# A change to a kernel

A Trainium2 kernel in Tile for eight cores. Each change is traced through the code before it is run; then its result is given, and at the end why.

## The inputs

From the reference program:

~~~python
kernel_name = 'mk_macaron_d1_jaxref_r4_429858'
_drawn_inputs = setup_float32
def setup_float32(seed: int=0):
    np.random.seed(seed)
    _w = jnp.asarray
    def _L0_attn_setup():
        import jax, jax.numpy as jnp
        import numpy as np
        def _sin_rpe(Lq, d_model, dtype):
            inv_freq = 1.0 / 10000.0 ** (jnp.arange(0, d_model, 2, dtype=jnp.float32) / d_model)
            pos = jnp.arange(-(Lq - 1), Lq, dtype=jnp.float32)
            ang = pos[:, None] * inv_freq[None, :]
            emb = jnp.zeros((2 * Lq - 1, d_model), dtype=jnp.float32)
            emb = emb.at[:, 0::2].set(jnp.sin(ang)).at[:, 1::2].set(jnp.cos(ang))
            return emb.astype(dtype)
        def _rel_shift(x):
            B, H, Lq, Lr = x.shape
            xp = jnp.concatenate([jnp.zeros((B, H, Lq, 1), x.dtype), x], axis=-1)
            xp = xp.reshape(B, H, Lr + 1, Lq)
            return xp[:, :, 1:].reshape(B, H, Lq, Lr)[..., Lr - Lq:]
        key = jax.random.key(0)
        ks = jax.random.split(key, 7)
        B, Lq, D, H = (1, 512, 256, 16)
        d_head = D // H
        s = 0.02
        return {'w': jax.random.normal(ks[0], (B, Lq, D), jnp.float32), 'Wq': jax.random.normal(ks[1], (D, D), jnp.float32) * s, 'Wk': jax.random.normal(ks[2], (D, D), jnp.float32) * s, 'Wv': jax.random.normal(ks[3], (D, D), jnp.float32) * s, 'Wr': jax.random.normal(ks[4], (D, D), jnp.float32) * s, 'u_bias': jax.random.normal(ks[5], (H, d_head), jnp.float32) * 0.02, 'v_bias': jax.random.normal(ks[6], (H, d_head), jnp.float32) * 0.02}
    _L0_attn_in = _L0_attn_setup()
    def _L0_ffn_setup():
        import jax, jax.numpy as jnp
        import numpy as np
        TOP_K = 2
        key = jax.random.key(0)
        k1, k2, k3, k4 = jax.random.split(key, 4)
        B_, S, D = (4, 2048, 256)
        E, R = (8, 16)
        x = jax.random.normal(k1, (B_, S, D), dtype=jnp.float32)
        Wg = jax.random.normal(k2, (D, E), dtype=jnp.float32) * 0.02
        A = jax.random.normal(k3, (E, D, R), dtype=jnp.float32) * 0.02
        Bm = jax.random.normal(k4, (E, R, D), dtype=jnp.float32) * 0.02
        return {'x': x, 'Wg': Wg, 'A': A, 'B': Bm}
    _L0_ffn_in = _L0_ffn_setup()
    _d = {'L0_attn_w': _L0_attn_in['w'], 'L0_attn_Wq': _L0_attn_in['Wq'], 'L0_attn_Wk': _L0_attn_in['Wk'], 'L0_attn_Wv': _L0_attn_in['Wv'], 'L0_attn_Wr': _L0_attn_in['Wr'], 'L0_attn_u_bias': _L0_attn_in['u_bias'], 'L0_attn_v_bias': _L0_attn_in['v_bias'], 'L0_ffn_Wg': _L0_ffn_in['Wg'], 'L0_ffn_A': _L0_ffn_in['A'], 'L0_ffn_B': _L0_ffn_in['B']}
    _x0 = _d['L0_attn_w']
    _d['L0_attn_w'] = jax.random.normal(jax.random.fold_in(jax.random.key(0), 1), (2, 2048, 256), dtype=_x0.dtype)
    del _x0
    return _d
def setup_float32(seed=0):
    import zlib
    import numpy as np
    out = dict(_drawn_inputs(seed))
    spreads = {}
    factors = {'L0_attn_Wq': 8.0,
     'L0_attn_Wk': 8.0,
     'L0_attn_Wv': 7.583,
     'L0_attn_Wr': 8.0,
     'L0_attn_u_bias': 8.0,
     'L0_attn_v_bias': 8.0,
     'L0_ffn_Wg': 3.617,
     'L0_ffn_A': 3.114,
     'L0_ffn_B': 3.123}
    for name, (base, spread) in spreads.items():
        noise = np.random.default_rng([zlib.crc32(name.encode()), seed]).standard_normal(out[name].shape)
        drawn = base * np.exp(spread * noise) if base else spread * noise
        out[name] = jnp.asarray(drawn.astype(out[name].dtype))
    for name, factor in factors.items():
        out[name] = (out[name] * factor).astype(out[name].dtype)
    return out
def setup_inputs():
    return {k: jnp.asarray(v).astype(jnp.bfloat16) for k, v in setup_float32(0).items()}
~~~

## The kernel

This version passes the check below.

~~~python
import numpy as np
import ml_dtypes
import concourse.bass as bass
from concourse import mybir
from concourse.kernels.custom_comms.mesh import tile_mesh_allgather_device, tile_mesh_alltoall_device
F32 = mybir.dt.float32
BF16 = mybir.dt.bfloat16
F16 = mybir.dt.float16
U8 = mybir.dt.uint8
AF = mybir.ActivationFunctionType
ALU = mybir.AluOpType
AX = mybir.AxisListType
PSUM = bass.MemoryType.PSUM
GROUPS = [list(range(8))]
L = 2048
D = 256
NF = 64
CH = 512
WIN = 1024
RANK = 111
SHIFT = 2.76
def input_shard_spec():
    eight = ("core_a", "core_b", "hbm")
    return {
        "L0_attn_Wq": (eight, None),
        "L0_attn_Wk": (eight, None),
        "L0_attn_Wv": (eight, None),
        "L0_attn_Wr": (eight, None),
        "L0_attn_u_bias": (eight, None),
        "L0_attn_v_bias": (eight, None),
    }
def _bf(a):
    return np.ascontiguousarray(a, dtype=np.float64).astype(np.float32).astype(ml_dtypes.bfloat16)
def _hf(a):
    return np.ascontiguousarray(a, dtype=np.float64).astype(np.float16)
def _tables():
    om = 1.0 / 10000.0 ** (np.arange(0, D, 2) / D)
    nh, ng, ext = 52, 12, 1.2
    step = 2 * np.pi / ((L + CH) * ext)
    nu = np.concatenate([om[:nh], (np.arange(ng) + 0.5) * step])
    def phi(y):
        return np.concatenate([np.sin(np.outer(y, nu)), np.cos(np.outer(y, nu))], 1)
    def emb(p):
        e = np.zeros((len(p), D))
        a = np.outer(p, om)
        e[:, 0::2] = np.sin(a)
        e[:, 1::2] = np.cos(a)
        return e
    dm = np.zeros((D, 8, 2 * NF))
    for ic in range(4):
        i0 = ic * CH
        for v in range(2):
            y = np.arange(-CH, i0 + CH + 1) if v == 0 else np.arange(i0 - CH, L)
            off = (L - 1 - i0) if v == 0 else (-i0 - 1 - L)
            p = phi(y)
            e = emb(y + off)
            lam = 1e-10 * len(y)
            dm[:, ic * 2 + v, :] = np.linalg.solve(p.T @ p + lam * np.eye(2 * NF), p.T @ e).T
    dm = dm.reshape(2, 128, 8, 128).transpose(1, 0, 2, 3)
    m = np.arange(WIN)
    ph = [phi(w * WIN + m) for w in range(2)]
    u, s, _ = np.linalg.svd(np.concatenate(ph, 1), full_matrices=False)
    u = u[:, :RANK] * np.sqrt(WIN)
    kb = np.zeros((128, 4, WIN))
    vt = np.zeros((128, 4, 2, 128))
    for g in range(4):
        rows = np.array([r for r in range(128) if not 32 * g <= r < 32 * g + 17])
        kb[rows, g, :] = u.T
        kb[32 * g + 16, g, :] = 1.0
        for w in range(2):
            vt[:, g, w, rows] = (u.T @ ph[w] / WIN).T
    l = np.arange(CH)
    tab = np.zeros((128, 2, CH))
    tab[:, 0] = np.concatenate([np.cos(np.outer(nu, l))] * 2, 0)
    tab[:, 1] = np.concatenate([np.sin(np.outer(nu, l))] * 2, 0)
    jj = np.arange(128)
    ident = np.eye(128)
    masks = np.zeros((128, 4, 128), np.uint8)
    masks[:] = (jj[:, None] >= jj[None, :])[:, None, :]
    rl = emb(np.array([-float(L)])).reshape(2, 128).T
    return _hf(dm), _hf(kb), _hf(vt), _hf(tab), _bf(ident), masks, _hf(rl)
class _Kernel:
    def __init__(self, tc, ins, out):
        self.tc, self.nc, self.ins, self.out = tc, tc.nc, ins, out
    def run(self):
        tc, nc = self.tc, self.nc
        from contextlib import ExitStack
        with ExitStack() as st:
            self.cp = st.enter_context(tc.tile_pool(name="const", bufs=1))
            self.wp = st.enter_context(tc.tile_pool(name="work", bufs=2))
            self.load()
            self.sa = st.enter_context(tc.tile_pool(name="sa", bufs=2, space=PSUM))
            self.mp = st.enter_context(tc.tile_pool(name="misc", bufs=4, space=PSUM))
            self.qa, self.dg, self.have = {}, {}, set()
            E = mybir.EngineType
            self.loaded = False
            self.queries, self.keys = set(), set()
            with tc.manual_schedule(engines={E.PE}):
                for _ in self.ffn1(0):
                    pass
                self.weights()
                self.second = self.ffn1(1)
                for _ in range(5):
                    next(self.second)
                self.rest = self.qkv(0)
                while next(self.rest) != "ready":
                    pass
                for _ in self.prep(0, (0,)):
                    if len(self.keys) < 4:
                        next(self.rest)
            self.loaded = True
            self.ptp = st.enter_context(tc.tile_pool(name="pt", bufs=18))
            with tc.manual_schedule(engines={E.PE, E.Activation, E.DVE}):
                self.attention()
            self.guard()
    def misc(self, shape, dt=F32, name="m"):
        return self.mp.tile(shape, dt, name=name, tag="m")
    def load(self):
        nc, cp, ins = self.nc, self.cp, self.ins
        dm, kb, vt, tab, ident, masks, rl = _tables()
        def const(name, arr, dt, eng):
            d = nc.inline_tensor(arr, name=name)
            t = cp.tile(list(arr.shape), dt, name="c_" + name)
            eng.dma_start(out=t[:], in_=d[:])
            return t
        pid = nc.sync.partition_id()
        self.xb = cp.tile([128, 4, 256], BF16, name="xb")
        xv = ins["L0_attn_w"].flatten_outer_dims().rearrange("(t c p) d -> c p t d", t=4, c=8)
        nc.sync.dma_start(out=self.xb[:], in_=xv[bass.ds(pid, 1)].rearrange("c p t d -> (c p) t d"))
        self.ident = const("ident", ident, BF16, nc.scalar)
        self.idh = cp.tile([128, 128], F16, name="idh")
        nc.vector.tensor_copy(self.idh[:], self.ident[:])
        self.ga = cp.tile([128, 2, 136], BF16, name="ga")
        self.gah = cp.tile([128, 2, 136], F16, name="gah")
        self.bmh = cp.tile([128, 256], F16, name="bmh")
        nc.scalar.dma_start(out=self.ga[:, :, 0:8], in_=ins["L0_ffn_Wg"].rearrange("(h p) e -> p h e", p=128))
        for h in range(2):
            nc.scalar.dma_start(
                out=self.ga[:, h, 8:136].rearrange("p (e r) -> p e r", e=8),
                in_=ins["L0_ffn_A"][:, h * 128 : (h + 1) * 128, :].rearrange("e p r -> p e r"),
            )
        self.bm = cp.tile([128, 256], BF16, name="bm")
        nc.scalar.dma_start(out=self.bm[:], in_=ins["L0_ffn_B"].rearrange("e r d -> (e r) d"))
        nc.scalar.copy(self.gah[:], self.ga[:])
        nc.scalar.copy(self.bmh[:], self.bm[:])
        self.wst = cp.tile([128, 256], BF16, name="wst")
        for k, n in enumerate(("L0_attn_Wq", "L0_attn_Wk", "L0_attn_Wv", "L0_attn_Wr")):
            nc.sync.dma_start(out=self.wst[32 * k : 32 * k + 32, :], in_=ins[n])
        self.ub = cp.tile([128, 1], BF16, name="ub")
        self.vb = cp.tile([128, 1], BF16, name="vb")
        nc.gpsimd.memset(self.ub[:], 0.0)
        nc.gpsimd.memset(self.vb[:], 0.0)
        for g in range(4):
            for t, n in ((self.ub, "L0_attn_u_bias"), (self.vb, "L0_attn_v_bias")):
                nc.sync.dma_start(out=t[32 * g : 32 * g + 16, :], in_=ins[n][g % 2].unsqueeze(1))
        self.dm = const("dm", dm, F16, nc.sync)
        self.vt = const("vt", vt, F16, nc.sync)
        self.tab = const("tab", tab, F16, nc.sync)
        self.masks = const("masks", masks, U8, nc.sync)
        self.rl = const("rl", rl, F16, nc.scalar)
        self.rlm = cp.tile([128, 2], F16, name="rlm")
        self.sd = cp.tile([128, 2, 16, 2], F16, name="sd")
        self.vb32 = cp.tile([128, 1], F32, name="vb32")
        self.ub32 = cp.tile([128, 1], F32, name="ub32")
        self.kaug = cp.tile([128, 4, L], F16, name="kaug")
        kbd = nc.inline_tensor(kb, name="kb")
        for g in range(4):
            for w in range(2):
                nc.sync.dma_start(out=self.kaug[:, g, w * WIN : (w + 1) * WIN], in_=kbd[:, g, :])
        self.half = cp.tile([128, 4], F32, name="half")
        nc.gpsimd.memset(self.half[:], -0.5)
        self.hmask = cp.tile([128, 2], F16, name="hmask")
        nc.gpsimd.memset(self.hmask[:], 0.0)
        self.blk = cp.tile([128, 128], BF16, name="blk")
        nc.gpsimd.memset(self.blk[:], 0.0)
        self.pick = cp.tile([128, 64], F16, name="pick")
        nc.gpsimd.memset(self.pick[:], 0.0)
        for g in range(4):
            r = slice(32 * g, 32 * g + 32)
            nc.gpsimd.memset(self.hmask[r, g % 2 : g % 2 + 1], 1.0)
            nc.gpsimd.memset(self.blk[r, r], 1.0)
            nc.gpsimd.memset(self.pick[r, 32 * (g % 2) + 16 : 32 * (g % 2) + 17], -SHIFT / (16 * CH))
        self.sel = cp.tile([128, 64], F16, name="sel")
        self.wt = cp.tile([128, 2, 4, 2, 32], F16, name="wt")
        nc.gpsimd.memset(self.wt[:], 0.0)
        self.vw = cp.tile([128, 2, 32], F16, name="vw")
        self.wrp = cp.tile([128, 8, 2, 128], F16, name="wrp")
        self.qu = cp.tile([128, L], F16, name="qu")
        self.qv = cp.tile([128, L + 2], F16, name="qv")
        nc.gpsimd.memset(self.qv[:, L : L + 2], 0.0)
        self.v = cp.tile([128, 2, 16, 2, 32], BF16, name="v")
        nc.vector.memset(self.v[:], 0.0)
        nc.vector.memset(self.v[:, :, :, :, 16:17], 1.0)
        self.fold = cp.tile([128, 32], BF16, name="fold")
        for g in range(4):
            r = slice(32 * g, 32 * g + 32)
            nc.vector.tensor_copy(self.fold[r, :], self.ident[r, r])
        self.x1 = cp.tile([128, 4, 256], F32, name="x1")
        self.every = [cp.tile([128, 8, 2, 2, 128], F16, name=f"every{b}") for b in range(2)]
        self.sums = cp.tile([128, 16, 4], F32, name="sums")
        width = [32, 32, 32, 34]
        self.send = [cp.tile([128, 8, width[t]], BF16, name=f"send{t}") for t in range(4)]
        self.recv = [cp.tile([128, 8, width[t]], BF16, name=f"recv{t}") for t in range(4)]
        self.y = [cp.tile([128, 1, 256], BF16, name=f"y{t}") for t in range(4)]
        self.all = [cp.tile([128, 8, 256], BF16, name=f"all{t}") for t in range(4)]
    def weights(self):
        nc = self.nc
        for h in range(2):
            ps = self.misc([128, 128], BF16, name="wtp")
            nc.tensor.transpose(ps[:], self.wst[:, h * 128 : h * 128 + 128], self.ident[:])
            nc.scalar.copy(self.wt[:, h, :, :, 0:16], ps[:].rearrange("p (w a b) -> p w a b", w=4, a=2))
            nc.scalar.copy(self.vw[:, h, :], ps[:, 64:96])
        for k in range(2):
            ps = self.misc([128, 512], name="wrps")
            for b in range(2):
                for h in range(2):
                    nc.tensor.matmul(
                        ps[64 * b : 64 * b + 64, :],
                        self.wt[:, h, 3, :, :].rearrange("p a b -> p (a b)"),
                        self.dm[:, h, 4 * k : 4 * k + 4, :].rearrange("p a b -> p (a b)"),
                        start=(h == 0),
                        stop=(h == 1),
                    )
            pv = ps[:].rearrange("p (a b) -> p a b", a=4)
            ks = slice(4 * k, 4 * k + 4)
            nc.scalar.copy(self.wrp[:, ks, 0, :], pv)
            nc.scalar.copy(self.wrp[:, ks, 1, 0:NF], pv[:, :, NF:])
            nc.scalar.mul(self.wrp[:, ks, 1, NF:], pv[:, :, 0:NF], -1.0)
        ps = self.misc([128, 1], name="rlps")
        for b in range(2):
            for h in range(2):
                nc.tensor.matmul(
                    ps[64 * b : 64 * b + 64, :],
                    self.wt[:, h, 3, :, :].rearrange("p a b -> p (a b)"),
                    self.rl[:, h : h + 1],
                    start=(h == 0),
                    stop=(h == 1),
                )
        rls = self.wp.tile([128, 1], F32, name="rls")
        nc.vector.tensor_copy(rls[:], ps[:])
        nc.vector.tensor_scalar(self.rlm[:], self.hmask[:], rls[:], None, ALU.mult)
        nc.vector.tensor_copy(self.vb32[:], self.vb[:])
        nc.vector.tensor_copy(self.ub32[:], self.ub[:])
    def norm(self, x, T, put):
        nc, wp = self.nc, self.wp
        st = wp.tile([128, T, 6], F32, name="st", tag=f"st{T}")
        mv = wp.tile([128, T, 2], F32, name="mv", tag=f"mv{T}")
        for t in range(T):
            nc.vector.bn_stats(st[:, t, :], x[:, t, :])
        for t in range(T):
            nc.vector.bn_aggr(mv[:, t, :], st[:, t, :])
        ve = wp.tile([128, T], F32, name="ve", tag=f"ve{T}")
        rs = wp.tile([128, T], F32, name="rs", tag=f"rs{T}")
        nc.vector.tensor_scalar(ve[:], mv[:, :, 1], 1e-5, None, ALU.add)
        nc.gpsimd.tensor_tensor(rs[:], ve[:], self.half[:, 0:T], ALU.pow)
        yield
        if self.loaded:
            yield
        xs = wp.tile([128, T, 256], F16, name="xs", tag=f"xs{T}")
        for t in range(T):
            nc.vector.tensor_scalar(xs[:, t, :], x[:, t, :], mv[:, t, 0:1], rs[:, t : t + 1], ALU.subtract, ALU.mult)
        yield
        ps = self.misc([128, 2, T, 128], F16, name="nps")
        for h in range(2):
            for t in range(T):
                nc.tensor.transpose(ps[:, h, t, :], xs[:, t, h * 128 : h * 128 + 128], self.idh[:])
        put(ps)
        yield
    def ffn(self, x, T, xout):
        nc, wp = self.nc, self.wp
        xt = wp.tile([128, 2, T, 128], F16, name="xt", tag=f"xt{T}")
        yield from self.norm(x, T, lambda ps: nc.vector.tensor_copy(xt[:], ps[:]))
        hp = self.misc([128, T, 136], name="hp")
        for t in range(T):
            for h in range(2):
                nc.tensor.matmul(hp[:, t, :], xt[:, h, t, :], self.gah[:, h, :], start=(h == 0), stop=(h == 1))
        hs = wp.tile([128, T, 136], F32, name="hs", tag=f"hs{T}")
        nc.vector.tensor_copy(hs[:], hp[:])
        lg = hs[:, :, 0:8]
        tp = wp.tile([128, T, 8], F32, name="tp", tag=f"tp{T}")
        for t in range(T):
            nc.vector.max(tp[:, t, :], lg[:, t, :])
        sm = wp.tile([128, T, 1], F32, name="sm", tag=f"sm{T}")
        nc.vector.tensor_tensor(sm[:], tp[:, :, 0:1], tp[:, :, 1:2], ALU.add)
        z = wp.tile([128, T, 8], F32, name="z", tag=f"z{T}")
        nc.vector.scalar_tensor_tensor(z[:], lg, -2.0, sm[:].to_broadcast([128, T, 8]), ALU.mult, ALU.add)
        nc.vector.tensor_scalar(z[:], z[:], 80.0, None, ALU.min)
        yield
        e = wp.tile([128, T, 8], F32, name="e", tag=f"e{T}")
        nc.scalar.activation(e[:], z[:], AF.Exp)
        mk = wp.tile([128, T, 8], F32, name="mk", tag=f"mk{T}")
        nc.vector.tensor_tensor(mk[:], lg, tp[:, :, 1:2].to_broadcast([128, T, 8]), ALU.is_ge)
        yield
        nc.vector.tensor_scalar(e[:], e[:], 1.0, None, ALU.add)
        nc.vector.reciprocal(e[:], e[:])
        cw = wp.tile([128, T, 8, 1], F32, name="cw", tag=f"cw{T}")
        nc.vector.tensor_tensor(cw[:, :, :, 0], mk[:], e[:], ALU.mult)
        hw = wp.tile([128, T, 8, 16], F16, name="hw", tag=f"hw{T}")
        nc.vector.tensor_tensor(
            hw[:], hs[:, :, 8:136].rearrange("p t (e r) -> p t e r", e=8), cw[:].to_broadcast([128, T, 8, 16]), ALU.mult
        )
        yield
        tps = self.misc([128, T, 128], F16, name="tps")
        for t in range(T):
            nc.tensor.transpose(tps[:, t, :], hw[:, t].rearrange("p e r -> p (e r)"), self.idh[:])
        ht = wp.tile([128, T, 128], F16, name="ht", tag=f"ht{T}")
        nc.vector.tensor_copy(ht[:], tps[:])
        yield
        op = self.misc([128, T, 256], name="op")
        for t in range(T):
            nc.tensor.matmul(op[:, t, :], ht[:, t, :], self.bmh[:], start=True, stop=True)
        nc.vector.scalar_tensor_tensor(xout, op[:], 0.5, x, ALU.mult, ALU.add)
        yield
    def ffn1(self, b):
        nc = self.nc
        s = slice(2 * b, 2 * b + 2)
        yield from self.ffn(self.xb[:, s, :], 2, self.x1[:, s, :])
        snd = self.cp.tile([128, 2, 2, 128], F16, name=f"snd{b}")
        yield from self.norm(self.x1[:, s, :], 2, lambda ps: nc.vector.tensor_copy(snd[:], ps[:]))
        tile_mesh_allgather_device(
            self.tc,
            self.every[b][:].rearrange("p R h t k -> p R (h t k)"),
            snd[:].rearrange("p h t k -> p (h t k)"),
            "R p f -> S p R f",
            replica_groups=GROUPS,
        )
    def qkv(self, b):
        nc = self.nc
        ev = self.every[b]
        r = slice(64 * b, 64 * b + 64)
        early = b == 0
        def proj(k, ic, name):
            tt, cc = ic // 2, ic % 2
            ps = self.misc([128, 512], name=name)
            for h in range(2):
                nc.tensor.matmul(
                    ps[r, :],
                    self.wt[:, h, k, :, :].rearrange("p a b -> p (a b)"),
                    ev[:, 4 * cc : 4 * cc + 4, h, tt, :],
                    start=(h == 0),
                    stop=(h == 1),
                )
            return ps
        def query(ic):
            tok = slice(ic * CH, ic * CH + CH)
            ps = proj(0, ic, "qps")
            aq = self.wp.tile([128, 512], F16, name="aq")
            if self.loaded and early:
                nc.scalar.activation(aq[r, :], ps[r, :], AF.Abs, bias=self.ub32[r, :])
                nc.scalar.activation(self.qv[r, tok], ps[r, :], AF.Identity, bias=self.vb32[r, :])
                nc.vector.tensor_scalar(self.qu[r, tok], ps[r, :], self.ub[r, :], None, ALU.add)
                yield
                yield
            elif self.loaded:
                nc.vector.tensor_scalar(self.qu[r, tok], ps[r, :], self.ub[r, :], None, ALU.add)
                nc.vector.tensor_scalar(self.qv[r, tok], ps[r, :], self.vb[r, :], None, ALU.add)
                yield
                nc.vector.scalar_tensor_tensor(aq[r, :], self.qu[r, tok], -1.0, self.qu[r, tok], ALU.mult, ALU.max)
                yield
                yield
            else:
                nc.scalar.activation(aq[r, :], ps[r, :], AF.Abs, bias=self.ub32[r, :])
                nc.scalar.activation(self.qv[r, tok], ps[r, :], AF.Identity, bias=self.vb32[r, :])
                nc.vector.tensor_scalar(self.qu[r, tok], ps[r, :], self.ub[r, :], None, ALU.add)
            sh = self.misc([128, 512], name="sh")
            nc.tensor.matmul(sh[r, :], self.sel[r, :], aq[r, :], start=True, stop=True)
            nc.vector.tensor_tensor(self.qu[r, tok], self.qu[r, tok], sh[r, :], ALU.add)
            self.queries.add((b, ic))
            yield
            ps = self.misc([128, 4, 2], name="sdps")
            for t in range(4):
                a = ic * CH + t * 128
                nc.tensor.matmul(ps[:, t, :], self.qv[r, a : a + 128], self.rlm[r, :], start=True, stop=True)
            nc.vector.tensor_scalar(self.sd[:, b, 4 * ic : 4 * ic + 4, :], ps[:], -1.0, None, ALU.mult)
            yield
        def key(ic):
            tok = slice(ic * CH, ic * CH + CH)
            ps = proj(1, ic, "kps")
            self.keys.add((b, ic))
            if ic == 0:
                ks = self.wp.tile([128, 1], F32, name="ks")
                kh = self.wp.tile([128, 1], BF16, name="kh")
                nc.vector.tensor_reduce(ks[r, :], ps[r, :], AX.X, ALU.add, apply_absolute_value=True)
                nc.vector.tensor_copy(kh[r, :], ks[r, :])
                if not early:
                    yield
                pk = self.misc([128, 1], name="pk")
                nc.tensor.matmul(pk[r, :], self.blk[r, r], kh[r, :], start=True, stop=True)
                nc.vector.tensor_copy(ks[r, :], pk[r, :])
                nc.vector.tensor_scalar(self.sel[r, :], self.pick[r, :], ks[r, :], None, ALU.mult)
            for hh in range(2):
                g = 2 * b + hh
                (nc.scalar.copy if early else nc.vector.tensor_copy)(
                    self.kaug[32 * g : 32 * g + 16, g, tok], ps[32 * g : 32 * g + 16, :]
                )
            yield
        yield from key(0)
        yield from query(0)
        yield from query(1)
        if early:
            yield "ready"
        for ic in range(1, 4):
            yield from key(ic)
        ps = self.misc([128, 16, 32], name="vps")
        for jt in range(16):
            for h in range(2):
                nc.tensor.matmul(
                    ps[:, jt, :], ev[:, jt % 8, h, jt // 8, :], self.vw[:, h, :], start=(h == 0), stop=(h == 1)
                )
        nc.vector.tensor_copy(self.v[:, b, :, :, 0:16], ps[:].rearrange("p j (a d) -> p j a d", a=2))
        yield
        for ic in range(2, 4):
            yield from query(ic)
    def variants(self, ic):
        return [(0, 0), (1, 0), (1, 1)] if ic < 2 else [(0, 0), (0, 1), (1, 1)]
    def prep(self, c, heads=(0, 1)):
        nc, wp = self.nc, self.wp
        b, ic = c // 4, c % 4
        units = [2 * c + hh for hh in heads]
        first = len(heads) == 1 and heads[0] == 0
        rot = {u: wp.tile([128, 2, CH], F16, name="rot", tag="rot", bufs=4) for u in units}
        for u in units:
            self.qa[u] = wp.tile([128, 3, CH], F16, name="qa", tag="qa", bufs=6)
            self.dg[u] = wp.tile([128, 4, 128], F16, name="dg", tag="dg", bufs=6)
        def turn(v, k, pr):
            gps = []
            for u in units:
                g = 2 * b + u % 2
                r = slice(32 * g, 32 * g + 32)
                gp = self.misc([128, 512], name="gp")
                nc.tensor.matmul(
                    gp[:],
                    self.wrp[r, 2 * ic + v, k, :],
                    self.qv[r, ic * CH + v : ic * CH + v + CH],
                    start=True,
                    stop=True,
                    tile_position=(32 * g, 0),
                )
                gps.append(gp)
            for u, gp in zip(units, gps):
                nc.vector.tensor_tensor(pr[u][:, k, :], gp[:], self.tab[:, k, :], ALU.mult)
        def proj(u, k):
            g = 2 * b + u % 2
            v, w = self.variants(ic)[k]
            q17 = slice(32 * g, 32 * g + 17)
            qp = self.misc([128, 512], name="qp")
            nc.tensor.matmul(qp[:], self.vt[:, g, w, :], rot[u][:, v, :], start=True, stop=True)
            qs = self.qu[q17, ic * CH : ic * CH + CH]
            if first:
                nc.scalar.copy(self.qa[u][:, k, :], qp[:])
                nc.vector.tensor_copy(self.qa[u][q17, k, :], qs)
            else:
                nc.vector.tensor_copy(self.qa[u][:, k, :], qp[:])
                nc.sync.dma_start(out=self.qa[u][q17, k, :], in_=qs)
        while not {(b, ic), (b, min(ic + 1, 3))} <= self.queries:
            yield
        for v in range(2):
            pr = {u: wp.tile([128, 2, CH], F16, name="pr", tag="pr", bufs=4) for u in units}
            for k in range(2):
                turn(v, k, pr)
                yield
            for u in units:
                (nc.vector if first else nc.gpsimd).tensor_tensor(
                    rot[u][:, v, :], pr[u][:, 0, :], pr[u][:, 1, :], ALU.add
                )
        for u in units:
            nc.gpsimd.tensor_tensor(
                self.dg[u][:],
                self.idh[:].unsqueeze(1).to_broadcast([128, 4, 128]),
                self.sd[:, b, 4 * ic : 4 * ic + 4, u % 2 : u % 2 + 1].to_broadcast([128, 4, 128]),
                ALU.mult,
            )
        yield
        for k in range(3):
            for u in units:
                proj(u, k)
                self.have.add((u, k))
                yield
    def pvs(self):
        nc = self.nc
        for u in range(16):
            c, hh = u // 2, u % 2
            b = c // 4
            o = None
            for m in range(4):
                while len(self.loc.get(u, [])) < 4 * m + 4 or self.loc[u][4 * m + 3][0] > self.now - 2:
                    yield
                if o is None:
                    o = self.misc([128, 512], name="ov")
                for q in range(4):
                    _, jt, pt, k = self.loc[u][4 * m + q]
                    nc.tensor.matmul(
                        o[32 * q : 32 * q + 32, :],
                        self.v[:, b, jt, hh, :],
                        pt[:, k, :],
                        start=(m == 0),
                        stop=(m == 3),
                        tile_position=(0, 32 * q),
                    )
                if m < 3:
                    yield
            ot = self.wp.tile([128, 512], BF16, name="ot", tag="ot")
            nc.vector.tensor_copy(ot[:], o[:])
            yield
            self.outcome(u, o, ot)
            if hh == 1 and c % 2 == 1:
                self.exchange(c // 2)
                self.light.append(self.finish(c // 2))
    def outcome(self, u, o, ot):
        nc, wp = self.nc, self.wp
        c, hh = u // 2, u % 2
        of = o[:, 0:72].rearrange("p (a b) -> p a b", a=4)
        for it in range(4):
            nc.tensor.matmul(
                of[:, it, 0:17], ot[:, it * 128 : it * 128 + 128], self.fold[:, 0:17], start=True, stop=True
            )
        rc = wp.tile([128, 4, 1], F32, name="rc", tag="rc")
        nc.vector.tensor_copy(self.sums[:, u, :], of[:, :, 16])
        nc.vector.reciprocal(rc[:], of[:, :, 16:17])
        nc.vector.tensor_tensor(
            self.send[c // 2][:, (c % 2) * 4 : (c % 2) * 4 + 4, hh * 16 : hh * 16 + 16],
            of[:, :, 0:16],
            rc[:].to_broadcast([128, 4, 16]),
            ALU.mult,
        )
    def qkv_rest(self):
        yield from self.rest
        yield from self.second
        for _ in range(4):
            yield
        yield from self.qkv(1)
    def exchange(self, t):
        if t == 3:
            self.verdict()
        tile_mesh_alltoall_device(self.tc, self.recv[t][:], self.send[t][:], replica_groups=GROUPS)
    def verdict(self):
        nc = self.nc
        ok = self.wp.tile([128, 2, 64], F32, name="ok")
        sums = self.sums[:].rearrange("p u t -> p (u t)")
        nc.vector.tensor_scalar(ok[:, 0, :], sums, 1e-30, None, ALU.is_ge)
        nc.vector.tensor_scalar(ok[:, 1, :], sums, 1e34, None, ALU.is_le)
        low = self.wp.tile([128, 1], F32, name="low")
        nc.vector.tensor_reduce(low[:], ok[:].rearrange("p a b -> p (a b)"), AX.X, ALU.min)
        bad = self.wp.tile([128, 1], F32, name="bad")
        nc.vector.tensor_scalar(bad[:], low[:], -1.0, 1.0, ALU.mult, ALU.add)
        nc.vector.tensor_copy(self.send[3][:, :, 32:34], bad[:].unsqueeze(1).to_broadcast([128, 8, 2]))
    def guard(self):
        nc, tc, wp = self.nc, self.tc, self.wp
        worst = wp.tile([128, 1], F32, name="worst")
        nc.vector.tensor_reduce(worst[:], self.recv[3][:, :, 32], AX.X, ALU.max)
        flag = wp.tile([128, 1], BF16, name="flag")
        nc.vector.tensor_copy(flag[:], worst[:])
        one = wp.tile([128, 1], BF16, name="one")
        nc.vector.memset(one[:], 1.0)
        ps = self.misc([128, 1], name="vote")
        nc.tensor.matmul(ps[0:1, :], flag[:], one[:], start=True, stop=True)
        vote = wp.tile([128, 1], mybir.dt.int32, name="votei")
        nc.vector.tensor_copy(vote[0:1, :], ps[0:1, :])
        count = nc.values_load(vote[0:1, 0:1], min_val=0, max_val=128)
        with tc.If(count > 0):
            self.redo()
    def redo(self):
        nc, wp = self.nc, self.wp
        idf = wp.tile([128, 128], F32, name="idf")
        nc.vector.tensor_copy(idf[:], self.ident[:])
        self.loc = {}
        for c in range(8):
            b, ic = c // 4, c % 4
            r = slice(64 * b, 64 * b + 64)
            tok = slice(ic * CH, ic * CH + CH)
            for _ in self.prep(c):
                pass
            for u in (2 * c, 2 * c + 1):
                hh = u % 2
                rm = wp.tile([128, CH], F32, name="rm")
                for jt in range(16):
                    if jt // 4 == ic:
                        self.aux(u, jt % 4)
                    s = self.scores([(u, jt)])
                    if jt == 0:
                        nc.vector.tensor_copy(rm[:], s[:, 0, :])
                    else:
                        nc.vector.tensor_tensor(rm[:], rm[:], s[:, 0, :], ALU.max)
                tp = self.misc([128, 4, 128], name="rmt")
                for it in range(4):
                    nc.tensor.transpose(tp[:, it, :], rm[:, it * 128 : it * 128 + 128], idf[:])
                mx = wp.tile([128, 4], F32, name="mx")
                nc.vector.tensor_reduce(mx[:], tp[:], AX.X, ALU.max)
                col = wp.tile([128, 4, 64], F32, name="mxc")
                nc.vector.memset(col[:], 0.0)
                nc.vector.tensor_scalar(col[:, :, 32 * hh + 16], mx[:], -1.0, None, ALU.mult)
                ps = self.misc([128, CH], name="mxp")
                for it in range(4):
                    nc.tensor.matmul(
                        ps[r, it * 128 : it * 128 + 128], col[:, it, :], idf[:], start=True, stop=True
                    )
                nc.vector.tensor_tensor(self.qu[r, tok], self.qu[r, tok], ps[r, :], ALU.add)
            for u in (2 * c, 2 * c + 1):
                hh = u % 2
                g = 2 * b + hh
                q17 = slice(32 * g, 32 * g + 17)
                for k in range(3):
                    nc.sync.dma_start(out=self.qa[u][q17, k, :], in_=self.qu[q17, tok])
                o = self.misc([128, CH], name="ov")
                for jt in range(16):
                    if jt // 4 == ic:
                        self.aux(u, jt % 4)
                    self.slot(0, [(u, jt)])
                    _, _, pt, k = self.loc[u][jt]
                    q = jt % 4
                    nc.tensor.matmul(
                        o[32 * q : 32 * q + 32, :],
                        self.v[:, b, jt, hh, :],
                        pt[:, k, :],
                        start=(jt < 4),
                        stop=(jt >= 12),
                        tile_position=(0, 32 * q),
                    )
                ot = wp.tile([128, CH], BF16, name="ot", tag="ot")
                nc.vector.tensor_copy(ot[:], o[:])
                self.outcome(u, o, ot)
        for t in range(4):
            self.exchange(t)
            for _ in self.finish(t):
                pass
    def finish(self, t):
        nc = self.nc
        if t < 3:
            for _ in range(3):
                yield
        x2 = self.wp.tile([128, 1, 256], F32, name="x2", tag="x2")
        nc.vector.tensor_tensor(
            x2[:, 0, :].rearrange("p (r f) -> p r f", r=8),
            self.x1[:, t, :].rearrange("p (r f) -> p r f", r=8),
            self.recv[t][:, :, 0:32],
            ALU.add,
        )
        y = self.y[t]
        yield
        yield from self.ffn(x2[:], 1, y[:])
        al = self.all[t]
        tile_mesh_allgather_device(self.tc, al[:], y[:, 0, :], "R p f -> S p R f", replica_groups=GROUPS)
        of = self.out.flatten_outer_dims()
        nc.sync.dma_start(out=of[t * 1024 : t * 1024 + 1024, :].rearrange("(r p) d -> p r d", r=8), in_=al[:])
    def attention(self):
        self.au, self.loc = {}, {}
        slots = self.plan()
        first = {}
        for n, banks in enumerate(slots):
            for u, jt in banks:
                first.setdefault(u // 2, n)
        preps = [self.prep(0, (1,))]
        self.light = []
        mid = [self.qkv_rest()]
        pv = self.pvs()
        self.now = 0
        def step(threads):
            for th in list(threads):
                if next(th, self) is self:
                    threads.remove(th)
        for n, banks in enumerate(slots):
            self.now = n
            for c in range(1, 8):
                if max(first[c] - 20, 0) == n:
                    preps.append(self.prep(c))
            self.slot(n, banks)
            if n + 1 < len(slots):
                for u, jt in slots[n + 1]:
                    if jt // 4 == (u // 2) % 4:
                        self.aux(u, jt % 4)
            if n % 2 == 0 or n > 110:
                next(pv, None)
            if n % 2 == 1 or n % 8 in (0, 4) or n < 18:
                step(preps)
            if n in (1, 3):
                step(preps)
            step(mid)
            if n < 5:
                step(mid)
            if n % 2 == 0:
                step(self.light)
        self.now = len(slots) + 2
        while preps or self.light or pv:
            if pv and next(pv, self) is self:
                pv = None
            step(self.light)
    def plan(self):
        slots, cur, u = [], [], -1
        diag, pure = [], []
        fresh = False
        while True:
            if not pure and not diag:
                u += 1
                if u == 16:
                    break
                f = 4 * ((u // 2) % 4)
                diag = [(u, f + d) for d in range(4)]
                pure = [(u, jt) for jt in range(16) if not f <= jt < f + 4]
                fresh = True
            if diag and not cur and not fresh:
                cur.append(diag.pop(0))
            else:
                cur.append((pure or diag).pop(0))
            if len(cur) == 2:
                slots.append(cur)
                cur = []
                fresh = False
        if cur:
            slots.append(cur)
        return slots
    def scores(self, banks):
        nc = self.nc
        s = self.sa.tile([128, 2, 512], F32, name="s", tag="s")
        picks = {}
        def mm(*a, **kw):
            ins = nc.tensor.matmul(*a, **kw)
            for j, p in picks.items():
                self.tc.declare_no_dep(ins.ins, p.ins, reason="different banks of the slot")
        for k, (u, jt) in enumerate(banks):
            c, hh = u // 2, u % 2
            b, ic = c // 4, c % 4
            g = 2 * b + hh
            vs = self.variants(ic)
            qa = self.qa[u]
            assert (u, 2) in self.have
            d = jt - 4 * ic
            kt = self.kaug[:, g, jt * 128 : jt * 128 + 128]
            if d < 0:
                mm(s[:, k, :], kt, qa[:, vs.index((0, jt // 8)), :], start=True, stop=True)
            elif d >= 4:
                up = vs.index((1, jt // 8))
                mm(s[:, k, :], kt, qa[:, up, :], start=True, stop=(d > 4))
                if d == 4:
                    mm(
                        s[:, k, 511:512],
                        self.idh[0:1, :],
                        self.sd[0:1, b, jt, hh : hh + 1],
                        start=False,
                        stop=True,
                    )
            else:
                low, up = vs.index((0, ic // 2)), vs.index((1, ic // 2))
                e = 128 * d - 1
                if d > 0:
                    mm(s[:, k, 0:e], kt, qa[:, up, 0:e], start=True, stop=True)
                e = max(e, 0)
                mm(s[:, k, e:512], kt, qa[:, low, e:512], start=True, stop=True)
                lo = 1 if d == 0 else 0
                picks[k] = nc.vector.copy_predicated(
                    s[:, k, 128 * d - 1 + lo : 128 * d + 127], self.masks[:, d, lo:128], self.au[u, d][:, lo:128]
                )
        return s
    def slot(self, n, banks):
        nc = self.nc
        s = self.scores(banks)
        pt = self.ptp.tile([128, 2, 512], BF16, name="pt", tag="pt")
        for k, (u, jt) in enumerate(banks):
            self.loc.setdefault(u, []).append((n, jt, pt, k))
        m = len(banks)
        nc.scalar.activation(
            pt[:, 0:m, :].rearrange("p a b -> p (a b)"), s[:, 0:m, :].rearrange("p a b -> p (a b)"), AF.Exp, scale=0.25
        )
    def aux(self, u, d):
        nc = self.nc
        c, hh = u // 2, u % 2
        b, ic = c // 4, c % 4
        g = 2 * b + hh
        up = self.variants(ic).index((1, ic // 2))
        self.au[u, d] = au = self.misc([128, 128], name="au")
        jt = 4 * ic + d
        lo = 1 if d == 0 else 0
        cols = slice(128 * d - 1 + lo, 128 * d + 127)
        nc.tensor.matmul(
            au[:, lo:128], self.kaug[:, g, jt * 128 : jt * 128 + 128], self.qa[u][:, up, cols], start=True, stop=False
        )
        nc.tensor.matmul(au[:, lo:128], self.idh[:], self.dg[u][:, d, lo:128], start=False, stop=True)
def kernel(tc, ins, outs):
    _Kernel(tc, {k: v[:] for k, v in ins.items()}, outs[0][:]).run()
~~~

## The check

Each version is built for the chip and then run in the instruction-level simulator with its race detector on. The run must end, and the outputs must be finite and agree with the reference within bounds. A version can fail by a data race, a semaphore race, a deadlock, NaN or inf, wrong values, a read of memory that it has not written, or a refusal by the build. The simulator fills memory that was never written with NaN and refuses most reads of bytes that still belong to an earlier tile. Tile gives a tile its slot at its first write; tiles of one tag take their slots in the order in which the code first writes them, while other ready work may be reordered; a deadlock over slots is found when the kernel is built. The race detector takes semaphore waits and drains, with what follows from them, as order. Queue order serves between TensorE's matmuls and transposes, except in the row-tile case below; on another engine it does not order a compute instruction's write after an earlier compute instruction's read, whatever the distance. It also counts as data races, when nothing orders them, two engines on one PSUM bank and 32-partition quadrant, reads included; two matmuls from different row tiles of one tiling mode into one bank and quadrant; and two Pool instructions in which different Q7 cores both read or both write the same 16 partitions, the cores being counted from each operand's start partition. A wait on an engine's compute instruction covers its earlier compute instructions. Most reads of SBUF or PSUM bytes last written under another tensor's name are refused, padding included.

## Change 1, to the kernel above

~~~diff
--- before.py
+++ after.py
@@ -93,7 +93,7 @@
             self.mp = st.enter_context(tc.tile_pool(name="misc", bufs=4, space=PSUM))
             self.qa, self.dg, self.have = {}, {}, set()
             E = mybir.EngineType
-            self.loaded = False
+            self.loaded, self.queue = False, []
             self.queries, self.keys = set(), set()
             with tc.manual_schedule(engines={E.PE}):
                 for _ in self.ffn1(0):
@@ -407,7 +407,7 @@
                 nc.tensor.matmul(
                     ps[:, jt, :], ev[:, jt % 8, h, jt // 8, :], self.vw[:, h, :], start=(h == 0), stop=(h == 1)
                 )
-        nc.vector.tensor_copy(self.v[:, b, :, :, 0:16], ps[:].rearrange("p j (a d) -> p j a d", a=2))
+        (nc.scalar.copy if early else nc.vector.tensor_copy)(self.v[:, b, :, :, 0:16], ps[:].rearrange("p j (a d) -> p j a d", a=2))
         yield
         for ic in range(2, 4):
             yield from query(ic)
@@ -438,7 +438,7 @@
                 )
                 gps.append(gp)
             for u, gp in zip(units, gps):
-                nc.vector.tensor_tensor(pr[u][:, k, :], gp[:], self.tab[:, k, :], ALU.mult)
+                self.later(nc.vector.tensor_tensor, pr[u][:, k, :], gp[:], self.tab[:, k, :], ALU.mult)
         def proj(u, k):
             g = 2 * b + u % 2
             v, w = self.variants(ic)[k]
@@ -446,12 +446,12 @@
             qp = self.misc([128, 512], name="qp")
             nc.tensor.matmul(qp[:], self.vt[:, g, w, :], rot[u][:, v, :], start=True, stop=True)
             qs = self.qu[q17, ic * CH : ic * CH + CH]
-            if first:
+            if c == 0:
                 nc.scalar.copy(self.qa[u][:, k, :], qp[:])
                 nc.vector.tensor_copy(self.qa[u][q17, k, :], qs)
             else:
-                nc.vector.tensor_copy(self.qa[u][:, k, :], qp[:])
-                nc.sync.dma_start(out=self.qa[u][q17, k, :], in_=qs)
+                self.later(nc.vector.tensor_copy, self.qa[u][:, k, :], qp[:])
+                self.later(nc.sync.dma_start, out=self.qa[u][q17, k, :], in_=qs)
         while not {(b, ic), (b, min(ic + 1, 3))} <= self.queries:
             yield
         for v in range(2):
@@ -460,8 +460,12 @@
                 turn(v, k, pr)
                 yield
             for u in units:
-                (nc.vector if first else nc.gpsimd).tensor_tensor(
-                    rot[u][:, v, :], pr[u][:, 0, :], pr[u][:, 1, :], ALU.add
+                self.later(
+                    (nc.vector if first else nc.gpsimd).tensor_tensor,
+                    rot[u][:, v, :],
+                    pr[u][:, 0, :],
+                    pr[u][:, 1, :],
+                    ALU.add,
                 )
         for u in units:
             nc.gpsimd.tensor_tensor(
@@ -474,8 +478,17 @@
         for k in range(3):
             for u in units:
                 proj(u, k)
+                yield
                 self.have.add((u, k))
-                yield
+    def later(self, op, *a, **kw):
+        if self.loaded:
+            self.queue.append((op, a, kw))
+        else:
+            op(*a, **kw)
+    def flush(self):
+        queue, self.queue = self.queue, []
+        for op, a, kw in queue:
+            op(*a, **kw)
     def pvs(self):
         nc = self.nc
         for u in range(16):
@@ -561,6 +574,7 @@
             self.redo()
     def redo(self):
         nc, wp = self.nc, self.wp
+        self.loaded = False
         idf = wp.tile([128, 128], F32, name="idf")
         nc.vector.tensor_copy(idf[:], self.ident[:])
         self.loc = {}
@@ -664,6 +678,7 @@
                 if max(first[c] - 20, 0) == n:
                     preps.append(self.prep(c))
             self.slot(n, banks)
+            self.flush()
             if n + 1 < len(slots):
                 for u, jt in slots[n + 1]:
                     if jt // 4 == (u // 2) % 4:
@@ -679,6 +694,7 @@
                 step(mid)
             if n % 2 == 0:
                 step(self.light)
+        self.flush()
         self.now = len(slots) + 2
         while preps or self.light or pv:
             if pv and next(pv, self) is self:
~~~

### Trace

1. The diff, hunk by hunk.
   - `run`: adds the Python list `self.queue`.
   - `qkv`: the `vps` evacuation into `self.v` moves to ScalarE for `early`.
   - `turn`: the `gp * tab` multiply, the reader of a misc bank (tag "m", `bufs=4`), goes through `later`.
   - `proj`: the ScalarE branch now holds for `c == 0` (both heads); otherwise the `qp` copy and the q17 DMA go through `later`.
   - `prep`: the `rot` add goes through `later`, and `have.add` moves behind the yield.
   - New `later` and `flush`; `redo` sets `self.loaded = False`.
   - `attention`: `flush()` after `self.slot`, and once after the loop.

2. `vps` on ScalarE. It reads fp32 PSUM and writes bf16 SBUF, which is legal for that engine. `self.v` was memset on VectorE before, columns 0:16 are overwritten, and Tile sees the write-after-write. The ones in column 16 are untouched. Closed.

3. `c == 0` in `proj`. For u = 1, g = 1, so q17 is partitions 32 to 48. ScalarE writes all 128 rows, then VectorE overwrites 17 of them from `qu`; both start at partition 32 and Tile orders the pair. Closed.

4. Could `proj` read `rot` before its deferred add has been emitted? This is tightest at n = 1 and n = 3, where `step(preps)` runs twice with no flush between. For `prep(0, (1,))`:
   - n = 0: `turn(0,0)`.
   - n = 1: the flush emits that multiply; first step `turn(0,1)`; second step queues the v = 0 add, then runs `turn(1,0)`.
   - n = 2: the flush emits the v = 0 add; the step runs `turn(1,1)`.
   - n = 3: the flush emits that multiply; first step queues the v = 1 add and emits `dg`; second step runs `proj(1, 0)`.

   `variants(0)[0]` is (0, 0), so that projection reads `rot[:, 0, :]`, added at the n = 2 flush. The v = 1 add leaves at the n = 4 flush, just before `proj(1, 1)`. No unwritten read here.

5. `have` against deferred copies. `have.add` now follows a yield. In `redo`, `self.loaded = False` makes `later` immediate. For u = 1, `(1, 2)` enters `have` at n = 6, and u = 1 is first scored in slot 8. The assertion holds there.

6. Do four misc banks still suffice? Formerly each `gp` was read in the same step that wrote it. Now it stays live until the next iteration's `flush`, which follows `self.slot(n + 1)`. Inside one iteration the order is `slot`, `flush`, `aux`, `pv`, `preps`, `mid`, `light`, so everything after `preps` runs with those banks still held. PE, Activation and DVE are all under `manual_schedule`, so their queues keep the code's order.

7. The plan, by hand. u = 0 starts fresh, so slot 0 is two pure tiles. Slots 1 to 4 each take one diagonal (d = 0 to 3) plus one pure, and slots 5 to 7 are pure: 8 slots per u. Thus `first[1] = 16`, and `max(16 - 20, 0) = 0`, so `prep(1)` is appended at n = 0 beside `prep(0, (1,))`. `aux` at n = 0 to 3 creates one `au` each, read by `copy_predicated` in the next slot.

8. Position of `mid`. Before attention, `self.rest` passes "ready" and then three `next` calls consume key(1), key(2) and key(3). Its steps are then: 1 `vps`; 2 query(2) projection; 3 an empty yield; 4 `sh` and `queries.add((0, 2))`; 5 `sdps`. Two steps run per iteration while n < 5: steps 1 and 2 at n = 0, 3 and 4 at n = 1, 5 and 6 at n = 2.

9. When does `prep(1)` begin to turn? It needs (0, 1) and (0, 2) in `queries`. At n = 0 and in both steps of n = 1 the latter is absent, because `mid` runs after `preps`. At n = 2 it is present, so `prep(1)` runs `turn(0, 0)` for two units, which writes two `gp` banks.

10. Misc count.
    - n = 1: `au` for slot 2, two `gp` of `prep(0, (1,))`, and one transient bank in `mid`. The total is 4, which fits.
    - n = 2: `flush` has released the earlier two. `aux` writes `au` for slot 3 (1). `pv` has no `ov` yet, since entry 3 of u = 0 came at slot 1 and 1 > 2 - 2. `prep(0, (1,))` runs `turn(1, 1)`: one `gp` (2). `prep(1)` runs `turn(0, 0)`: two `gp` (4). All three multiplies wait in `self.queue`. `mid` step 5 then asks for `sdps`, a fifth tile of tag "m".

11. Can anything free a bank for `sdps`? The three `gp` banks are freed by multiplies emitted at the n = 3 flush. On the DVE queue these stand behind `nc.vector.tensor_scalar(self.sd[...], ps[:], -1.0, ...)`, which reads `sdps`. The `au` bank is freed by `copy_predicated` in slot 3, also behind that instruction on DVE, and dependent on slot 3's score matmuls, which stand behind the `sdps` matmul on PE. So the `sdps` matmul needs a bank, every bank needs a later DVE instruction, and DVE is held at the `sdps` reader. The cycle is closed.

12. Could a different bank supply help? The misc pool has 4 and `sa` has 2 buffers of 2 banks, which together are the 8 banks the Trainium skill's PSUM page gives per partition. `sdps` is a tile of tag "m", whose slots are the 4 misc banks, so it cannot jump elsewhere. No printed line releases a `gp` early.

13. Remaining places. The deferred q17 DMA follows its copy in the same queue, and Tile orders both. The final `flush` covers the last iteration. Neither matters ahead of step 11.

14. Weighing. No data race or wrong value was found in the traced trips. The wait over misc slots at n = 2 follows from fixed Python order and fixed PE and DVE queues, so it does not depend on timing, and it is met at build. The forecast is a deadlock over PSUM slots.

Verdict before the run: it deadlocks (chance of passing: 4 in 100).

### Result

The version deadlocked.

~~~text
concourse.bass_interp.DeadlockException: Deadlock detected!
Tile sdps_575 (needed by I-576, InstMatmult from kernel.py::373) is waiting for a slot of tag 'm' of pool 'misc' (bufs=4); all of that tag's slots are held by au_564, gp_567, gp_571, gp_573.
If the tiles on a line above must be live at the same time, raise bufs= for their tag or give some of them another tag.
Core 0, ins I-577, InstMatmult from kernel.py::373 deadlocked waiting for instruction I-576, InstMatmult from kernel.py::373 to start in instruction I-577
Core 0, ins I-578, InstMatmult from kernel.py::373 deadlocked waiting for instruction I-577, InstMatmult from kernel.py::373 to start in instruction I-578
Core 0, ins I-580, InstTensorScalarPtr from kernel.py::374 deadlocked waiting for instruction I-578, InstMatmult from kernel.py::373 to complete in instruction I-580
Core 0, ins I-580, InstTensorScalarPtr from kernel.py::374 deadlocked waiting for instruction I-577, InstMatmult from kernel.py::373 to complete in instruction I-580
Core 0, ins I-580, InstTensorScalarPtr from kernel.py::374 deadlocked waiting for instruction I-576, InstMatmult from /opt
~~~

## Trying a fix

Steps 10 and 11 found it: `sdps_575`, needed by I-576, lacks a slot of tag 'm'. The holders are `au_564` and `gp_567`, `gp_571`, `gp_573`, whose multiplies were unemitted when `sdps` was requested. I-580 is step 11's blocked `tensor_scalar`. The message is cut. `misc` must emit pending readers at every allocation site.

~~~diff
--- before.py
+++ after.py
@@ -115,4 +115,5 @@
             self.guard()
     def misc(self, shape, dt=F32, name="m"):
+        self.flush()
         return self.mp.tile(shape, dt, name=name, tag="m")
     def load(self):
~~~

At every new tile of tag "m" no reader is left in `self.queue`, so the banks held are those of the passing kernel, also in the double steps at n = 1 and n = 3. Deferral past the next `slot` remains where nothing else takes a bank. Flushing keeps queue order, and `proj` flushes before reading `rot`. The remaining risks are the later `have.add` and slots of `pr` or `qa`; by count both fit. Chance of passing: 86 in 100.

The patched version passed the check.

The run confirms that no closed wait over tag "m" remains and that the later `have.add` passes; the patched version was not run on a chip. The patch cures the fault for the check. It gives up the deferral wherever another `misc` request comes before the next `flush`, for the `rot` adds and q17 DMAs in the queue too.

## Why change 1 failed

The rule is stated under "The check": a tile gets its slot at its first write, and tiles of one tag are first written in code order. `manual_schedule` fixes the PE and DVE queues, and a slot cannot serve a request when the reader that would free it stands in its queue behind an instruction that waits for the requested tile, here the `tensor_scalar` that reads `sdps`. Before the change, `turn` emitted each multiply in the step that wrote the bank, ahead of `mid`.

On a chip. The build stops while the instructions are being ordered, so no program exists and nothing reaches a chip.

On a chip. The build stops while the instructions are being ordered, so no program exists and nothing reaches a chip.

The trace in hindsight. The forecast was right, and by the real cause. Steps 10 and 11 decided it, and they hold. So do steps 7 to 9, which give the place: `first[1]` is 16, and `mid` reaches `sdps` on its fifth step at n = 2.

Step 12's view that no `gp` is freed early agrees with the result. The first run stopped in the build and so did not test the closures of steps 2, 3, 4 and 13. The patched version passed with the ScalarE copies, the moved `have.add` and the final `flush` in it, though no run tested one of them alone.

To carry over. When the last reader of a PSUM tile is deferred past other requests of the same tag, under fixed engine orders, count the tag's live tiles at each request between the write and the deferred read, with all concurrent generators stepped together.
